# A change to a kernel

A Trainium2 kernel in Tile. Each change is traced through the code before it is run; then its result is given, and at the end why.

## The inputs

From the reference program:

~~~python
kernel_name = 'mk_prb_d2_jaxref_r8_d4d57d'
~~~

The reference program's inputs, by name, type and shape:

~~~text
L0_attn_X: float32 [8, 256, 128]
L0_attn_ln_g: float32 [128]
L0_attn_ln_b: float32 [128]
L0_attn_W_up1: float32 [256, 128]
L0_attn_conv_w: float32 [256, 1, 4]
L0_attn_conv_b: float32 [256]
L0_attn_W_ll: float32 [288, 256]
L0_attn_b_ll: float32 [288]
L0_attn_A_log: float32 [256, 16]
L0_attn_W_up2: float32 [256, 128]
L0_attn_W_down: float32 [128, 256]
L0_attn_b_down: float32 [128]
L0_ffn_Wr: float32 [128, 8]
L0_ffn_W1: float32 [8, 128, 512]
L0_ffn_b1: float32 [8, 512]
L0_ffn_W2: float32 [8, 512, 128]
L0_ffn_b2: float32 [8, 128]
L1_attn_Wq: float32 [8, 16, 16]
L1_attn_Wk: float32 [8, 16, 16]
L1_attn_Wv: float32 [8, 16, 16]
L1_attn_W1: float32 [128, 128]
L1_attn_W2: float32 [128, 128]
L1_attn_gn_w: float32 [128]
L1_attn_gn_b: float32 [128]
L1_ffn_Wr: float32 [128, 16]
L1_ffn_br: float32 [16]
L1_ffn_W1: float32 [16, 128, 512]
L1_ffn_b1: float32 [16, 512]
L1_ffn_W2: float32 [16, 512, 128]
L1_ffn_b2: float32 [16, 128]
~~~

## The kernel

This version passes the check below. Parts that the changes do not touch are left out, as marked.

~~~python
from contextlib import ExitStack
import concourse.bass as bass
import concourse.tile as tile
from concourse import mybir
from concourse.masks import make_identity
from concourse._compat import with_exitstack
F32 = mybir.dt.float32
I32 = mybir.dt.int32
BF16 = mybir.dt.bfloat16
AF = mybir.ActivationFunctionType
ALU = mybir.AluOpType
AX = mybir.AxisListType
PSUM = bass.MemoryType.PSUM
P = 128
NB = 8
L = 256
NT = NB * L
NC = NT // P
DM = 128
D = 256
ND = D // P
N = 16
K = 4
E0 = 8
CAP = 512
NS = CAP // P
LO = 32
HI = CAP // LO
DI = 512
NH = DI // P
E1 = 16
HEADS = 8
HD = DM // HEADS
EPS = 1e-5
BLK = 512
NBLK = NT // BLK
NG = 4
EXP_LN = 6
PADL = L + K - 1
SB = 3
BK = 64
T1 = 2 * NT // P + E1 - 1
ROW1 = DM + 2
WB = DI + NH * DM + NH
EDGES = L // BK - 1
CROW = 32
BCW = CROW + N
FRONT = 11
@with_exitstack
def block_kernel(ctx: ExitStack, tc: tile.TileContext, a: dict, out: bass.AP):
    nc = tc.nc
    def bc(ap, axis, n):
        shape = list(ap.shape)
        shape.insert(axis, n)
        return ap.unsqueeze(axis).to_broadcast(shape)
    const = ctx.enter_context(tc.tile_pool(name="const", bufs=1))
    dram = ctx.enter_context(tc.tile_pool(name="dram", bufs=1, space=bass.MemoryType.DRAM))
    xn_d = dram.tile([NT, DM + E0], F32, name="xn_d")
    acc_d = dram.tile([NT, DM], F32, name="acc_d")
    xs_d = dram.tile([T1 * P, ROW1], F32, name="xs_d")
    C_d = dram.tile([NB, N * L], F32, name="C_d")
    y_d = dram.tile([2 * NT + T1 * P, DM], F32, name="y_d")
    ident = const.tile([P, P], F32, name="ident")
    make_identity(nc, ident)
    ones = const.tile([P, P], F32, name="ones")
    nc.gpsimd.memset(ones, 1.0)
    triu = const.tile([P, P], F32, name="triu")
    nc.gpsimd.affine_select(
        out=triu, in_=ones, compare_op=ALU.is_gt, fill=0.0, base=0,
        pattern=[[1, P]], channel_multiplier=-1,
    )
    eye = const.tile([P, BK], F32, name="eye")
    nc.vector.tensor_reduce(
        eye, ident.rearrange("p (r j) -> p j r", j=BK), AX.X, ALU.add
    )
    step = const.tile([P, BK], F32, name="step")
    nc.vector.tensor_copy(step, eye)
    nc.vector.tensor_sub(step[:, 1:], step[:, 1:], eye[:, 0 : BK - 1])
    less = const.tile([P, BLK // BK], F32, name="less")
    nc.vector.tensor_scalar(less, eye[:, 0 : BLK // BK], -1.0, None, ALU.mult)
    ones_b = const.tile([P, P], BF16, name="ones_b")
    nc.vector.tensor_copy(ones_b, ones)
    triu_b = const.tile([P, P], BF16, name="triu_b")
    nc.vector.tensor_copy(triu_b, triu)
    eps_t = const.tile([P, 1], F32, name="eps_t")
    nc.gpsimd.memset(eps_t, EPS)
    iota_i = const.tile([P, P], I32, name="iota_i")
    nc.gpsimd.iota(iota_i, pattern=[[1, P]], base=0, channel_multiplier=0)
    iota_f = const.tile([P, P], F32, name="iota_f")
    nc.vector.tensor_copy(iota_f, iota_i)
    tok_i = const.tile([P, 2, NC], I32, name="tok_i")
    nc.gpsimd.iota(tok_i[:, 0, :], pattern=[[0, NC]], base=0, channel_multiplier=NC)
    nc.gpsimd.iota(tok_i[:, 1, :], pattern=[[1, NC]], base=0, channel_multiplier=0)
    tok_f = const.tile([P, 2, NC], F32, name="tok_f")
    nc.vector.tensor_copy(tok_f, tok_i)
    runs = const.tile([P, E0, NC], F32, name="runs")
    nc.gpsimd.memset(runs, 1.0)
    nc.gpsimd.memset(runs[:, :, 0:1], 0.0)
    runs1 = const.tile([P, E1, NC], F32, name="runs1")
    nc.gpsimd.memset(runs1, 1.0)
    nc.gpsimd.memset(runs1[:, :, 0:1], 0.0)
    zrow = const.tile([P, DM + 1], F32, name="zrow")
    nc.gpsimd.memset(zrow, 0.0)
    free_i = const.tile([P, T1], I32, name="free_i")
    nc.gpsimd.iota(free_i, pattern=[[P, T1]], base=2 * NT, channel_multiplier=1)
    xs_v = xs_d.rearrange("(t p) d -> p t d", p=P)
    unused = []
    rev_i = const.tile([P, E1], I32, name="rev_i")
    nc.gpsimd.iota(rev_i, pattern=[[-1, E1]], base=E1, channel_multiplier=0)
    rev_f = const.tile([P, E1], F32, name="rev_f")
    nc.vector.tensor_copy(rev_f, rev_i)
    def load(name, shape, src=None, pool=const):
        t = pool.tile(shape, F32, name=name + "_sb")
        tf = t.rearrange("p a b -> p (a b)") if src is not None and len(src.shape) < len(shape) else t
        nc.sync.dma_start(tf, a[name] if src is None else src)
        return t
    mid = ctx.enter_context(tc.tile_pool(name="mid", bufs=1))
    ypr = mid.tile([P, NC, DM], F32, name="ypr")
    def order(i, j):
        tc.add_manual_dep(
            i.ins, j.ins.name,
            mybir.DependencyInfo(mybir.DependencyClass.NoSync, mybir.DependencyReason.DATA),
            reason="order",
        )
    def after_all(i, *groups):
        for g in groups:
            for j in g:
                tc.add_manual_dep(
                    i.ins, j.ins.name,
                    mybir.DependencyInfo(mybir.DependencyClass.Sync, mybir.DependencyReason.DATA),
                    reason="rows by index",
                )
    with ExitStack() as l0:
        ET = mybir.EngineType
        l0.enter_context(tc.manual_schedule(engines={ET.PE, ET.Activation, ET.DVE, ET.Pool}))
        main = l0.enter_context(tc.tile_pool(name="main", bufs=1))
        ps_u = l0.enter_context(tc.tile_pool(name="ps_u", bufs=2, space=PSUM))
        ps_y = l0.enter_context(tc.tile_pool(name="ps_y", bufs=1, space=PSUM))
        ps_m = l0.enter_context(tc.tile_pool(name="ps_m", bufs=2, space=PSUM))
        py = ps_y.tile([P, 2, 2 * L], F32, name="py")
        pyv = py[:, :, 0:L].rearrange("p i (d l) -> p i d l", d=ND)
        tab = py[:, 0, L:]
        def bank(name, shape):
            return ps_m.tile(shape, F32, name=name, tag="m")
        def exp_and_ln():
            nc.scalar.add_instruction(
                mybir.InstLoadActFuncSet(
                    name=nc.get_next_instruction_name(), act_func_set_id=EXP_LN, ins=[], outs=[]
                )
            )
        dg = main.tile([P, ND, N, BK], F32, name="dg")
        sc = main.tile([P, E0, NC], F32, name="sc")
        XnT = main.tile([P, NB, PADL], F32, name="XnT")
        wcv = main.tile([P, K, D], F32, name="wcv")
        An = main.tile([P, ND, N], F32, name="An")
        rA = main.tile([P, ND, N], F32, name="rA")
        def load0(*args):
            return load(*args, pool=main)
        x = main.tile([P, NC, DM], F32, name="x", tag="c8")
        xv = a["x"].rearrange("(c p) d -> p c d", p=P)
        for q in range(4):
            nc.sync.dma_start(x[:, 4 * q : 4 * q + 4, :], xv[:, 4 * q : 4 * q + 4, :])
        alog = load0("alog", [P, ND, N], a["alog"].rearrange("(c p) n -> p c n", p=P))
        wup1 = load0("wup1", [P, D])
        conv_w = main.tile([P, K, D], F32, name="conv_w", tag="Cb", bufs=3)
        nc.sync.dma_start(
            conv_w.rearrange("p k d -> p (k d)"),
            a["conv_w"].rearrange("k d -> (k d)").partition_broadcast(P),
        )
        ln_g = load0("ln_g", [P, 1])
        ln_b = load0("ln_b", [P, 1])
        wr0 = load0("wr0", [P, E0])
        conv_b = load0("conv_b", [P, ND])
        NK = (1 << SB) - 1
        bits = main.tile([P, 30 // SB, NK], I32, name="bits")
        nc.sync.dma_start(
            bits.rearrange("p a b -> p (a b)"),
            a["bits"].rearrange("a b -> (a b)").partition_broadcast(P),
        )
        wup2 = load0("wup2", [P, D])
        wll = load0("wll", [P, ND, D + BCW], a["wll"].rearrange("(c p) e -> p c e", p=P))
        bll_d = load0("bll_d", [P, ND])
        bll_bc = load0("bll_bc", [BCW, 1])
        bdown = load0("bdown", [P, DM], a["bdown"].partition_broadcast(P))
        b1_0 = load0("b1_0", [P, E0, NH])
        wdown = main.tile([P, ND, 2, DM], F32, name="wdown_sb")
        for j in range(2):
            nc.sync.dma_start(
                wdown[j * BK : (j + 1) * BK],
                a["wdown"].rearrange("(c i p) e -> p c i e", p=BK, i=2),
            )
        b2x = load0("b2x", [P, NB, DM])
        st = main.tile([P, NC, 6], F32, name="st")
        mv = main.tile([P, NC, 2], F32, name="mv")
        sd = main.tile([P, NC], F32, name="sd")
        exp_and_ln()
        nc.scalar.activation(An, alog, AF.Exp)
        nc.scalar.activation(sd[:, 0:1], eps_t, AF.Sqrt)
        nc.gpsimd.memset(XnT[:, :, 0 : K - 1], 0.0)
        for c in range(NC):
            if c == 8:
                nc.vector.tensor_scalar(An, An, -1.0, None, ALU.mult)
                nc.vector.reciprocal(rA, An)
            nc.vector.bn_stats(st[:, c, :], x[:, c, :])
            nc.vector.bn_aggr(mv[:, c, :], st[:, c, :])
        nc.scalar.activation(sd, mv[:, :, 1], AF.Sqrt, bias=eps_t)
        for dc in range(ND):
            for n in range(0, N, 8):
                nc.gpsimd.tensor_tensor(
                    dg[:, dc, n : n + 8], bc(eye, 1, 8), bc(rA[:, dc, n : n + 8], 2, BK), ALU.mult
                )
        nc.gpsimd.tensor_tensor(wcv, bc(wup1, 1, K), conv_w, ALU.mult)
        rs = main.tile([P, NC], F32, name="rs")
        nc.vector.reciprocal(rs, sd)
        vi = main.tile([P, NC], F32, name="vi")
        nc.vector.tensor_mul(vi, mv[:, :, 1], rs)
        nc.vector.tensor_mul(vi, vi, rs)
        nc.scalar.activation(vi, vi, AF.Sqrt, bias=eps_t)
        nm = main.tile([P, NC], F32, name="nm")
        nc.vector.scalar_tensor_tensor(nm, mv[:, :, 0], -1.0, rs, ALU.mult, ALU.mult)
        xn = main.tile([P, NC, DM], F32, name="xn", tag="d8")
        xh = main.tile([P, NC, DM], F32, name="xh", tag="a8")
        def normalize(c):
            nc.vector.tensor_scalar(
                xn[:, c, :], x[:, c, :], mv[:, c, 0:1], rs[:, c : c + 1], ALU.subtract, ALU.mult
            )
        normalize(0)
        nc.vector.reciprocal(vi, vi)
        rv = main.tile([P, NC], F32, name="rv")
        nc.vector.tensor_mul(rv, rs, vi)
        nc.vector.tensor_mul(nm, nm, vi)
        xnT = main.tile([P, NT], F32, name="xnT", tag="b8")
        pts = {}
        def transposes(h, lo, src, nm_):
            if lo == 0:
                pts[h, nm_] = ps_u.tile([P, 8, P], F32, name=f"pt_{nm_}{h}", tag="u")
            for j in range(lo, lo + 4):
                nc.tensor.transpose(pts[h, nm_][:, j, :], src[:, 8 * h + j, :], ident)
        for h in range(2):
            for g in range(2):
                q = 2 * h + g
                cols = slice(q * BLK, (q + 1) * BLK)
                for c in range(4 * q, 4 * q + 4):
                    nc.scalar.activation(
                        xh[:, c, :], x[:, c, :], AF.Identity,
                        bias=nm[:, c : c + 1], scale=rv[:, c : c + 1],
                    )
                    if c:
# ... lines 249 to 251 left out
                nc.scalar.activation(
                    XnT[:, 2 * q : 2 * q + 2, K - 1 :],
                    pts[h, "xh"][:, 4 * g : 4 * g + 4, :].rearrange("p (b j) l -> p b (j l)", j=2),
                    AF.Identity, bias=ln_b, scale=ln_g,
                )
                nc.vector.tensor_copy(
                    xnT[:, cols], pts[h, "xn"][:, 4 * g : 4 * g + 4, :].rearrange("p j l -> p (j l)")
                )
        xn_dv = xn_d.rearrange("(p c) d -> p c d", p=P)
        nc.sync.dma_start(xn_dv[:, :, 0:DM], xn)
        xm = {}
        gate, delta, xT, BT, xE = {}, {}, {}, {}, {}
        def front(q):
            cols = slice(q * BLK, (q + 1) * BLK)
            win = slice(2 * q, 2 * q + 2)
            xq = main.tile([P, ND, BLK], F32, name=f"xm{q}", tag="xm", bufs=2)
            gq = main.tile([P, 2, ND, 2, P], F32, name=f"gate{q}", tag="gate", bufs=2)
            xm[q], gate[q] = xq, gq
            for dc in range(ND):
                for h in range(2):
                    pu = bank(f"pu{dc}_{h}_{q}", [P, L])
                    for k in range(K):
                        nc.tensor.matmul(
                            pu, wcv[:, k, dc * P : (dc + 1) * P], XnT[:, 2 * q + h, k : k + L],
                            start=(k == 0), stop=(k == K - 1),
                        )
                    nc.scalar.activation(
                        xq[:, dc, h * L : (h + 1) * L], pu, AF.Silu if q == 0 else AF.Identity,
                        bias=conv_b[:, dc : dc + 1],
                    )
                    yield
            for i in range(2):
                pg = bank(f"pg{i}_{q}", [P, ND, 2, P])
                for dc in range(ND):
                    for j in range(2):
                        nc.tensor.matmul(
                            pg[j * BK : (j + 1) * BK, dc],
                            wup2[:, dc * P + i * BK : dc * P + (i + 1) * BK],
                            XnT[:, win, K - 1 + j * P : K - 1 + (j + 1) * P],
                            start=True, stop=True,
                        )
                if q == 0:
                    nc.scalar.activation(gq[:, i], pg, AF.Silu)
                else:
                    nc.scalar.copy(gq[:, i], pg)
            yield
            if q:
                for f in (
                    xq.rearrange("p d l -> p (d l)"), gq.rearrange("p i d b l -> p (i d b l)")
                ):
                    nc.scalar.activation(f, f, AF.Silu)
            exp_and_ln()
            dq = main.tile([P, ND, BLK], F32, name=f"delta{q}", tag="delta", bufs=2)
            z = main.tile([P, ND, BLK], F32, name=f"z{q}", tag="z")
            w = main.tile([P, ND, BLK], F32, name=f"w{q}", tag="w")
            delta[q] = dq
            for dc in range(ND):
                pd = bank(f"pd{dc}_{q}", [P, BLK])
                for kc in range(ND):
                    nc.tensor.matmul(
                        pd, wll[:, kc, dc * P : (dc + 1) * P], xq[:, kc, :],
                        start=(kc == 0), stop=(kc == ND - 1),
                    )
                nc.scalar.activation(dq[:, dc, :], pd, AF.Relu, bias=bll_d[:, dc : dc + 1])
                nc.scalar.activation(z[:, dc, :], pd, AF.Abs, bias=bll_d[:, dc : dc + 1])
                yield
            nc.scalar.activation(z, z, AF.Exp, scale=-1.0)
            nc.scalar.activation(w, z, AF.Identity, bias=ones[:, 0:1])
            pb = bank(f"pbc{q}", [BCW, BLK])
            for kc in range(ND):
                nc.tensor.matmul(
                    pb, wll[:, kc, D:], xq[:, kc, :], start=(kc == 0), stop=(kc == ND - 1)
                )
            BC = main.tile([BCW, BLK], F32, name=f"BC{q}", tag="BC")
            nc.scalar.activation(BC, pb, AF.Identity, bias=bll_bc)
            CB = main.tile([N, BLK], F32, name=f"CB{q}", tag="CB")
            nc.scalar.copy(CB, BC[CROW:])
            nc.sync.dma_start(
                C_d[2 * q : 2 * q + 2].rearrange("b (n l) -> n b l", l=L),
                BC[CROW:, :].rearrange("n (b l) -> n b l", l=L),
            )
            yield
            nc.vector.tensor_mul(CB, CB, BC[0:N])
            nc.vector.scalar_tensor_tensor(z, w, -1.0, z, ALU.add, ALU.subtract)
            nc.scalar.activation(w, w, AF.Ln)
            BTq = main.tile([P, 8, N + 2], F32, name=f"BT{q}", tag="BT", bufs=2)
            BT[q] = BTq
            pbt = bank(f"pbt{q}", [P, 8, N + 2])
            own = [(slice(0, BK), slice(2, N + 2)), (slice(BK, P), slice(0, N))]
            for rows, at in own:
                for j in range(8):
                    nc.tensor.matmul(
                        pbt[rows, j, at], BC[0:N, j * BK : (j + 1) * BK], ident[0:N, 0:N],
                        start=True, stop=True,
                    )
            for rows, at in own:
                nc.scalar.copy(BTq[rows, :, at], pbt[rows, :, at])
            pe = bank(f"pe{q}", [P, D + N])
            ends = [slice(r * BK, r * BK + BLK // BK) for r in range(2)]
            at = slice(BK - 1, L - BK, BK)
            for kc in range(ND + 1):
                for rows in ends:
                    xw = (xq[:, kc] if kc < ND else BC[0:N])[:, BK - 1 :: BK]
                    nc.tensor.matmul(
                        pe[rows, kc * P : min((kc + 1) * P, D + N)], xw,
                        ident if kc < ND else ident[0:N, 0:N], start=True, stop=True,
                    )
            xe = main.tile([P, D + N], F32, name=f"xe{q}", tag="xe", bufs=2)
            be = main.tile([P, 2, N, EDGES], F32, name=f"be{q}", tag="be", bufs=2)
            for rows in ends:
                nc.scalar.copy(xe[rows], pe[rows])
            for rows in ends:
                nc.gpsimd.tensor_tensor(
                    be[rows],
                    bc(less[rows].rearrange("p (b e) -> p b e", b=2)[:, :, 0:EDGES], 2, N),
                    bc(xe[rows, D:], 1, 2).unsqueeze(3).to_broadcast([BLK // BK, 2, N, EDGES]),
                    ALU.mult,
                )
            xE[q] = xe, be
            for i in range(2):
                px = bank(f"pxT{q}_{i}", [P, 2, D])
                for c in range(2):
                    for kc in range(ND):
                        nc.tensor.transpose(
                            px[:, c, kc * P : (kc + 1) * P],
                            xq[:, kc, (2 * i + c) * P : (2 * i + c + 1) * P], ident,
                        )
                b = 2 * q + i
                xTb = main.tile([P, 2, D], F32, name=f"xT{b}", tag="xT", bufs=3)
                xSb = main.tile([P, 2, D], F32, name=f"xS{b}", tag="xS", bufs=3)
                nc.scalar.copy(xTb, px)
                nc.sync.dma_start(xSb[0:BK], xTb[BK:P])
                nc.sync.dma_start(xSb[BK:P], xTb[0:BK])
                xT[b] = xTb, xSb
                if i == 0:
                    nc.gpsimd.tensor_sub(dq, dq, z)
                    yield
            nc.vector.tensor_add(dq, dq, w)
            complete.add(q)
            yield
            if q == 0:
                pr = bank("prA", [N, D])
                for dc in range(ND):
                    nc.tensor.transpose(pr[:, dc * P : (dc + 1) * P], rA[:, dc, :], ident)
                nc.scalar.activation(rAT, pr, AF.Copy, scale=-1.0)
            for dc in range(ND):
                pq = bank(f"pq{dc}_{q}", [P, BLK])
                nc.tensor.matmul(
                    pq, rAT[:, dc * P : (dc + 1) * P], CB, start=True, stop=True
                )
                nc.vector.tensor_mul(xq[:, dc, :], pq, xq[:, dc, :])
# ... lines 403 to 408 left out
        rAT = main.tile([N, D], F32, name="rAT")
        idx = main.tile([P, E0, NS], I32, name="idx")
        gs = main.tile([P, E0, NS], F32, name="gs")
        GT = main.tile([P, P], F32, name="GT")
# ... lines 413 to 416 left out
        def small(name, dt=F32, **kw):
            return main.tile([P, E0, NC], dt, name=name, **kw)
        def search():
            for i in range(30 // SB):
# ... lines 421 to 423 left out
                ge = main.tile([P, NK, E0, NC], BF16, name=f"ge{i}", tag="ge")
# ... lines 425 to 427 left out
                cp = main.tile([P, NK, E0], BF16, name=f"cp{i}", tag="cp", bufs=2)
# ... lines 429 to 436 left out
                keep = main.tile([P, NK, E0], I32, name=f"keep{i}", tag="keep", bufs=2)
                nc.vector.tensor_scalar(keep, pc, CAP - 0.5, None, ALU.is_ge)
                m = main.tile([P, E0], I32, name=f"m{i}", tag="m", bufs=2)
# ... lines 440 to 444 left out
            def before(v, inc, tag):
                pp = bank(f"pp_{tag}", [P, E0, NC])
                ppf = pp.rearrange("p e c -> p (e c)")
                nc.tensor.matmul(ppf, triu, v.rearrange("p e c -> p (e c)"), start=True, stop=False)
                nc.tensor.matmul(ppf, ones, inc.rearrange("p e c -> p (e c)"), start=False, stop=True)
                return pp
            def runs_before(v, tag):
                inc = small(f"inc_{tag}", tag="inc")
                nc.vector.tensor_tensor_scan(
                    inc.rearrange("p e c -> p (e c)"), runs.rearrange("p e c -> p (e c)"),
                    v.rearrange("p e c -> p (e c)"), 0.0, ALU.mult, ALU.add,
                )
                nc.vector.tensor_sub(inc, inc, v)
                return inc
# ... lines 459 to 463 left out
            cgt = main.tile([P, E0], F32, name="cgt")
# ... lines 465 to 470 left out
            room = main.tile([P, E0], F32, name="room")
# ... lines 472 to 477 left out
            G = main.tile([P, 2, NB, E0], F32, name="G", tag="rr")
# ... lines 479 to 499 left out
        def select(e):
            ol = main.tile([P, NC, LO], BF16, name=f"ol{e}", tag="ol")
# ... lines 502 to 504 left out
            oh = main.tile([P, NC, HI], F32, name=f"oh{e}", tag="oh")
# ... lines 506 to 508 left out
            rr = main.tile([P, NC, 2, HI], BF16, name=f"rr{e}", tag="rr")
# ... lines 510 to 518 left out
            tk = main.tile([P, 2, NS], I32, name=f"tk{e}", tag="tk", bufs=2)
# ... lines 520 to 524 left out
            xg = main.tile([P, NS, DM + E0], F32, name=f"xg{e}", tag="xg", bufs=2)
# ... lines 526 to 536 left out
            if e % 4 == 0:
                XgT[e // 4] = main.tile(
# ... lines 539 to 558 left out
        def experts():
            w12 = {}
            def weights(e):
                w1 = main.tile([P, DI], F32, name=f"w1_{e}", tag="w1", bufs=2)
                nc.sync.dma_start(w1, a["w1_0"][e])
                w2 = main.tile([P, NH, DM], F32, name=f"w2_{e}", tag="w2", bufs=2)
                nc.sync.dma_start(w2, a["w2_0"][e].rearrange("(c p) m -> p c m", p=P))
                w12[e] = w1, w2
            weights(0)
            late = None
            for e in range(E0):
# ... lines 570 to 572 left out
                ht = main.tile([P, NH, CAP], F32, name=f"ht{e}", tag=("c8", "d8")[e % 2])
# ... lines 574 to 592 left out
                for s in range(NS):
# ... lines 594 to 599 left out
                    oc = main.tile([P, DM], F32, name=f"oc{e}_{s}", tag="oc", bufs=4)
# ... lines 601 to 608 left out
        PER = len(units) // NB
        Bd, Cb, pys, U, ab, hh = {}, {}, {}, {}, {}, {}
        def spread_c(b, g):
            t = main.tile([P, NG, L], F32, name=f"Cb{b}_{g}", tag="Cb", bufs=3)
            nc.sync.dma_start(
                t.rearrange("p n l -> p (n l)"),
                C_d[b, g * NG * L : (g + 1) * NG * L].partition_broadcast(P),
            )
            Cb[b, g] = t
        def spread_b(b, g):
            t = main.tile([P, 4, 2, BK], F32, name=f"Bd{b}_{g}", tag="Bd", bufs=3)
            j = 4 * (b % 2)
            engine = nc.gpsimd if 4 * b + g < 6 else nc.vector
            for i in range(2):
                w = slice(2 * i, 2 * i + 2)
                engine.tensor_tensor(
                    t[:, w], step.unsqueeze(1).unsqueeze(1).to_broadcast([P, 2, 2, BK]),
                    bc(BT[b // 2][:, j + 2 * i : j + 2 * i + 2, NG * g + 2 : NG * g + 4], 3, BK),
                    ALU.mult,
                )
            Bd[b, g] = t
        def x_times_b(k):
            b, g, dc = units[k]
            U[k] = ps_u.tile([P, NG, L], F32, name=f"u{k}", tag="u")
            for c in range(2):
                for half in range(2):
                    for r in range(2):
                        rows = slice(r * BK, (r + 1) * BK)
                        t0 = c * P + half * BK
                        nc.tensor.matmul(
                            U[k][:, 2 * r : 2 * r + 2, t0 : t0 + BK],
                            xT[b][r ^ half][rows, c, dc * P : (dc + 1) * P],
                            Bd[b, g][rows, 2 * c + half],
                            start=(c == 0 and half == 0), stop=False,
                        )
            for r in range(2):
                rows = slice(r * BK, r * BK + BLK // BK)
                n = NG * g + 2 * r
                nc.tensor.matmul(
                    U[k][:, 2 * r : 2 * r + 2, BK:L:BK], xE[b // 2][0][rows, dc * P : (dc + 1) * P],
                    xE[b // 2][1][rows, b % 2, n : n + 2, :], start=False, stop=True,
                )
        def decays(k):
            b, g, dc = units[k]
            assert b // 2 in complete
            ab[k] = main.tile([P, NG, L], F32, name=f"ab{k}", tag="ab", bufs=3)
            for n in range(NG):
                nc.scalar.activation(
                    ab[k][:, n, :], delta[b // 2][:, dc, (b % 2) * L : (b % 2 + 1) * L], AF.Exp,
                    scale=An[:, dc, g * NG + n : g * NG + n + 1],
                )
        def steps(k):
            hh[k] = main.tile([P, NG, L], F32, name=f"h{k}", tag="h", bufs=4)
            for n in range(NG):
                i = nc.vector.tensor_tensor_scan(
                    hh[k][:, n, :], U[k][:, n, :], ab[k][:, n, :], 0.0, ALU.add, ALU.mult
                )
            return i
        def times_c(k, w):
            b, g, dc = units[k]
            nc.gpsimd.tensor_mul(hh[k][:, w], hh[k][:, w], Cb[b, g][:, w])
        def sums(k):
            b, g, dc = units[k]
            assert b // 2 in surplus
            for n in range(-1 if g == 0 else 0, NG):
                for i, j in ((0, 0), (1, 1), (0, 1), (1, 0)):
                    rows, cols = slice(i * BK, (i + 1) * BK), slice(j * BK, (j + 1) * BK)
                    if n < 0:
                        w, t0 = eye[rows, :], (b % 2) * L + j * P
                        src = xm[b // 2][rows, dc, t0 : t0 + P]
                    else:
                        w, src = dg[rows, dc, g * NG + n, :], hh[k][rows, n, j * P : (j + 1) * P]
                    nc.tensor.matmul(
                        pyv[cols, i, dc, :], w, src, start=(n < 0 and dc == 0),
                        stop=(k % PER == PER - 1 and n == NG - 1),
                    )
        def gated(b):
            t = gate[b // 2][:, :, :, b % 2, :]
            nc.vector.tensor_mul(t, pyv, t)
        def down(b):
            po = [bank(f"pyo{b}_{j}", [P, DM]) for j in range(2)]
            for d in range(ND):
                for i in range(2):
                    for j in range(2):
                        rows = slice(j * BK, (j + 1) * BK)
                        nc.tensor.matmul(
                            po[j], gate[b // 2][rows, i, d, b % 2, :], wdown[rows, d, i, :],
                            start=(d == 0 and i == 0), stop=False,
                        )
            for j in range(2):
                rows = slice(j * BK, (j + 1) * BK)
                nc.tensor.matmul(po[j], GT[rows, :], b2x[rows, b, :], start=False, stop=True)
            for j in range(2):
                nc.scalar.copy(ypr[:, 2 * b + j, :], po[j])
        pl = bank("pl", [P, NC, E0])
        for c in range(NC):
            nc.tensor.matmul(
                pl[:, c, :], xnT[:, c * P : (c + 1) * P], wr0, start=True, stop=True
            )
        mx = main.tile([P, NC], F32, name="mx")
        nc.vector.tensor_reduce(mx, pl, AX.X, ALU.max)
        ex = main.tile([P, NC, E0], F32, name="ex")
        nc.vector.tensor_tensor(ex, pl, bc(mx, 2, E0), ALU.subtract)
        exp_and_ln()
        nc.scalar.activation(ex, ex, AF.Exp)
        sm = main.tile([P, NC], F32, name="sm")
        nc.vector.tensor_reduce(sm, ex, AX.X, ALU.add)
        nc.vector.reciprocal(sm, sm)
        nc.vector.tensor_mul(ex, ex, bc(sm, 2, E0))
        nc.sync.dma_start(xn_dv[:, :, DM:], ex)
        nc.vector.tensor_copy(sc, ex.rearrange("p c e -> p e c"))
        nc.vector.memset(thr, 0)
        find = search()
        next(find)
        front0 = front(0)
        for i in range(FRONT - 1):
            next(front0)
            if i % 2 and i < 10:
                next(find)
        spread_c(0, 0)
        spread_b(0, 0)
        spread_b(0, 1)
        decays(0)
        x_times_b(0)
        decays(1)
        def base():
            for h in range(4):
                t = x[:, 4 * h : 4 * h + 4, :]
                nc.gpsimd.tensor_add(t, t, xn[:, 4 * h : 4 * h + 4, :])
                yield
                nc.gpsimd.tensor_add(t, t, bc(bdown, 1, 4))
                yield
            acc0.append(nc.sync.dma_start(acc_d.rearrange("(p c) d -> p c d", p=P), x))
        acc0 = []
        running = [front0, find, base()]
        START = {0: front(1), 16: front(2), 32: front(3)}
        SEL0 = None
        parts = 0
        chains, fronts = [], []
        chosen = 0
        PACE = 5
        work = experts()
        for k in range(len(units) + 4):
            if k in START:
                fronts = [START[k]]
                first_unit = k + 16
                running.insert(0, START[k])
            if k < len(units):
                if k >= PER + 2 and (k - 2) % PER == 0:
                    gated((k - 2) // PER - 1)
                b, g, dc = units[k]
                scanned = steps(k)
            downs = PER + 4 <= k < len(units) and (k - 4) % PER == 0
            part = None
            hidden = parts % 5 == 0 and parts // 5 in ready and not downs
            if parts % 5:
                part = next(work, None)
# ... lines 766 to 777 left out
            if k + 2 < len(units):
                decays(k + 2)
                if dc == 0:
                    spread_c(*units[k + 2][0:2])
            if k + 4 < len(units) and dc == 0:
                spread_b(*units[k + 4][0:2])
            if k < len(units):
                if k >= PER + 4 and (k - 4) % PER == 0:
                    down((k - 4) // PER - 1)
            elif k == len(units) + 1:
                gated(NB - 1)
            elif k == len(units) + 2:
                down(NB - 1)
            for t in list(running):
                if t in chains and part == "hidden":
                    continue
                if t in fronts:
                    late = k + 15 - fronts.count(t) > first_unit
                    if (downs or part == "hidden") and not late:
                        continue
                    fronts.append(t)
                if next(t, 0) == 0:
                    running.remove(t)
                    if t is find:
                        SEL0 = k + 1
            if SEL0 is not None and k >= SEL0 and (k - SEL0) % PACE == 0 and chosen < E0:
                t = select(chosen)
                chains.append(t)
# ... lines 806 to 808 left out
            if k == 20:
                i = nc.sync.dma_start(xs_v[:, :, 0 : DM + 1], bc(zrow, 1, T1))
                after_all(i, [scanned])
                unused.append(i)
            if k == 40:
                with nc.allow_non_contiguous_dma(reason="one word of each row"):
                    unused.append(
                        nc.sync.dma_start(xs_v[:, :, DM + 1 :], free_i.bitcast(F32).unsqueeze(2))
                    )
        for _ in work:
# ... lines 819 to 824 left out
    main = l1.enter_context(tc.tile_pool(name="main1", bufs=1))
    work = l1.enter_context(tc.tile_pool(name="work1", bufs=2))
    ps_a = l1.enter_context(tc.tile_pool(name="ps_a", bufs=6, space=PSUM))
    ps_r = l1.enter_context(tc.tile_pool(name="ps_r", bufs=2, space=PSUM))
    def bank1(name, shape):
        return ps_a.tile(shape, F32, name=name, tag="a")
    x1 = main.tile([P, NC, DM], F32, name="x1")
    accv = acc_d.rearrange("(p c) d -> p c d", p=P)
    quarter = [slice(4 * q, 4 * q + 4) for q in range(4)]
    for qs in quarter:
        after_all(nc.sync.dma_start(x1[:, qs, :], accv[:, qs, :]), added)
    wr1 = load("wr1", [P, E1])
    br1 = load("br1", [P, E1], a["br1"].partition_broadcast(P))
    wq = [load(f"wq{g}", [P, P]) for g in range(2)]
    wk = [load(f"wk{g}", [P, P]) for g in range(2)]
# ... lines 840 to 847 left out
    vz = [main.tile([P, 4, HEADS, 2 * HD], F32, name=f"vz{i}") for i in range(2)]
    for t in vz:
        nc.gpsimd.memset(t, 0.0)
    xk = main.tile([P, NC, 2, ROW1], F32, name="xk")
    for k in range(2):
        nc.gpsimd.iota(
            xk[:, :, k, DM + 1].bitcast(I32), pattern=[[1, NC]], base=k * NT,
            channel_multiplier=NC,
        )
    xn = xk[:, :, 0, 0:DM]
    st = main.tile([P, NC, 6], F32, name="st1")
    mv = main.tile([P, NC, 2], F32, name="mv1")
    sd = main.tile([P, NC], F32, name="sd1")
    rs = main.tile([P, NC], F32, name="rs1")
    xnT = main.tile([P, NT], F32, name="xn1T")
    pw = bank1("pw", [P, P])
    nc.tensor.matmul(pw, wvT, cen, start=True, stop=True)
    wv = const.tile([P, P], F32, name="wv")
    nc.scalar.copy(wv, pw)
    nc.scalar.activation(sd[:, 0:1], eps_t, AF.Sqrt)
    pl = bank1("pl1", [P, NC, E1])
    def deviation(q):
        qs = quarter[q]
        nc.vector.tensor_add(x1[:, qs, :], x1[:, qs, :], ypr[:, qs, :])
        for c in range(4 * q, 4 * q + 4):
            nc.vector.bn_stats(st[:, c, :], x1[:, c, :])
        for c in range(4 * q, 4 * q + 4):
            nc.vector.bn_aggr(mv[:, c, :], st[:, c, :])
        nc.scalar.activation(sd[:, qs], mv[:, qs, 1], AF.Sqrt, bias=eps_t)
    def normal(q):
        qs = quarter[q]
        nc.vector.reciprocal(rs[:, qs], sd[:, qs])
        pt = bank1(f"pt1_{q}", [P, BLK])
        for c in range(4 * q, 4 * q + 4):
            nc.vector.tensor_scalar(
                xn[:, c, :], x1[:, c, :], mv[:, c, 0:1], rs[:, c : c + 1],
                ALU.subtract, ALU.mult,
            )
        for j in range(4):
            nc.tensor.transpose(pt[:, j * P : (j + 1) * P], xn[:, 4 * q + j, :], ident)
        nc.scalar.copy(xnT[:, q * BLK : (q + 1) * BLK], pt)
    def logits(q):
        for c in range(4 * q, 4 * q + 4):
            nc.tensor.matmul(
                pl[:, c, :], xnT[:, c * P : (c + 1) * P], wr1, start=True, stop=True
            )
    deviation(0)
# ... lines 895 to 902 left out
    decay = main.tile([P, HEADS, 3 * P], F32, name="decay_sb")
# ... lines 904 to 906 left out
    def project_qk(q, g):
        for nm, w in (("q", wq[g]), ("k", wk[g])):
            t = main.tile([P, BLK], F32, name=f"{nm}T{g}_{q}", tag=f"{nm}T{g}", bufs=2)
            pq = bank1(f"p{nm}{g}_{q}", [P, BLK])
            nc.tensor.matmul(pq, w, xnT[:, q * BLK : (q + 1) * BLK], start=True, stop=True)
            nc.scalar.copy(t, pq)
            qk[q, nm, g] = t
    def project_v(q):
        pv = bank1(f"pv{q}", [P, 4, DM])
        for j in range(4):
            c = 4 * q + j
            nc.tensor.matmul(pv[:, j, :], xnT[:, c * P : (c + 1) * P], wv, start=True, stop=True)
        for g in range(2):
            nc.scalar.copy(
                vz[q % 2].rearrange("p c (i g) e -> p c i g e", g=2)[:, :, :, g, g * HD : (g + 1) * HD],
                pv.rearrange("p c (i g e) -> p c i g e", g=2, e=HD)[:, :, :, g, :],
            )
    pr = main.tile([P, NC, E1], F32, name="pr")
    nc.vector.tensor_add(pr, pl, bc(br1, 1, NC))
    mx = main.tile([P, NC], F32, name="mx1")
# ... lines 927 to 931 left out
    sm = main.tile([P, NC], F32, name="sm1")
# ... lines 933 to 935 left out
    sg = main.tile([P, NT], F32, name="sg")
# ... lines 937 to 941 left out
    left = main.tile([P, NC, E1], F32, name="left")
    hits = []
    for k in range(2):
# ... lines 945 to 947 left out
        hit = main.tile([P, NC, E1], F32, name=f"hit{k}")
# ... lines 949 to 970 left out
    def decayed(b, g, ps):
        sts = []
        for i in range(4):
            t = work.tile([P, 3 * P], F32, name=f"st{b}_{g}_{i}", tag="st", bufs=8)
            done = nc.vector.tensor_mul(t, ps[i], decay[:, 2 * i + g, :])
            sts.append(t)
        if 4 <= 2 * b + g - 1 + 4 < AHEAD:
            weights(2 * b + g + 3, done)
        return sts
    def values(b, g, sts, pret):
        b0 = (b % 2) * L
        z = vz[(b // 2) % 2]
        for part in range(2):
            for i in range(4):
                cols = slice(part * 2 * P, (part + 2) * P if part == 0 else 3 * P)
                nc.tensor.matmul(
                    pret[32 * i : 32 * i + 32, b0 + part * P : b0 + L],
                    z[:, 2 * (b % 2) + part, 2 * i + g, :], sts[i][:, cols],
                    start=(g == 0 and part == 0), stop=(g == 1 and part == 1),
                )
    def norm(q, pret):
        cols = slice(q * BLK, (q + 1) * BLK)
        sq = work.tile([P, BLK], F32, name=f"sq{q}", tag="sq", bufs=2)
        nc.scalar.activation(sq, pret, AF.Square)
        rt = work.tile([P, BLK], F32, name=f"rt{q}", tag="rt", bufs=2)
# ... lines 996 to 999 left out
        nc.scalar.activation(sq, pvar, AF.Sqrt, bias=eps_t)
# ... lines 1001 to 1016 left out
    mark = main.tile([P, E1, NC], F32, name="mark")
# ... lines 1018 to 1020 left out
    mark_b = main.tile([P, E1, NC], BF16, name="mark_b")
    nc.vector.tensor_copy(mark_b, mark)
    inc = main.tile([P, E1, NC], F32, name="inc1")
# ... lines 1024 to 1027 left out
    last_b = main.tile([P, E1], BF16, name="last_b")
    nc.vector.tensor_copy(last_b, inc[:, :, NC - 1])
    exc_b = main.tile([P, E1, NC], BF16, name="exc_b")
# ... lines 1031 to 1042 left out
    tl_i = main.tile([P, E1], I32, name="tl_i")
    nc.vector.tensor_scalar(tl_i, pn, float(P - 1), None, ALU.add)
    nc.vector.tensor_scalar(tl_i, tl_i, 7, None, ALU.logical_shift_right)
    tl = main.tile([P, E1], F32, name="tl")
    nc.vector.tensor_copy(tl, tl_i)
    end = main.tile([P, E1], F32, name="end")
    nc.vector.tensor_tensor_scan(end, ones[:, 0:E1], tl, 0.0, ALU.mult, ALU.add)
    base = main.tile([P, E1], F32, name="base")
    nc.vector.tensor_sub(base, end, tl)
    place = main.tile([P, E1, NC], F32, name="place")
# ... lines 1053 to 1056 left out
    for k in range(2):
        nc.vector.tensor_mul(hits[k], hits[k], place.rearrange("p e c -> p c e"))
        t = main.tile([P, NC], I32, name=f"pos{k}")
# ... lines 1060 to 1063 left out
    tb = main.tile([P, T1, E1], F32, name="tb")
    nc.vector.tensor_tensor(tb, bc(end, 1, T1), bc(iota_f[:, 0:T1], 2, E1), ALU.is_le)
    bank_f = main.tile([P, T1], F32, name="bank_f")
    nc.vector.tensor_reduce(bank_f, tb, AX.X, ALU.add)
    bank_i = main.tile([P, T1], I32, name="bank_i")
# ... lines 1069 to 1081 left out
    gt1 = main.tile([P, NC, E1], F32, name="gt1")
    nc.vector.tensor_mul(gt1, pr, mark.rearrange("p e c -> p c e"))
    gT = main.tile([E1, NT], F32, name="gT")
    def gate_rows(q):
        pt = bank1(f"pgt{q}", [E1, BLK])
        for j in range(4):
            nc.tensor.transpose(pt[:, j * P : (j + 1) * P], gt1[:, 4 * q + j, :], ident)
        nc.scalar.copy(gT[:, q * BLK : (q + 1) * BLK], pt)
    G = 4
    AHEAD = 12
    xt, ws, xTs, hids = {}, {}, {}, {}
    def rows(g):
        n = min(G, T1 - G * g)
        t = work.tile([P, G, ROW1], F32, name=f"xt{g}", tag="xt", bufs=4)
        after_all(nc.sync.dma_start(t[:, 0:n, :], xs_v[:, G * g : G * g + n, :]), unused, sent)
        xt[g] = t
    def weights(t, after=None):
        w = work.tile([P, WB], F32, name=f"wb{t}", tag="wb", bufs=AHEAD)
        b = nc.sync.value_load(bank_i[0:1, t : t + 1], min_val=0, max_val=E1 - 1)
        i = nc.sync.dma_start(w, a["bank"][bass.ds(b, 1)].rearrange("o p d -> (o p) d"))
        if after is not None:
            after_all(i, [after])
        ws[t] = w
    put = []
    def tile_in(t):
        pt = bank1(f"pxt{t}", [P, P])
        nc.tensor.transpose(pt, xt[t // G][:, t % G, 0:DM], ident)
        xTs[t] = work.tile([P, P], F32, name=f"xT{t}", tag="xT", bufs=3)
        nc.vector.tensor_copy(xTs[t], pt)
    def tile_hidden(t):
# ... lines 1112 to 1117 left out
        hids[t] = work.tile([P, NH, P], F32, name=f"hid{t}", tag="hid", bufs=3)
# ... lines 1119 to 1123 left out
    def tile_out(t):
        w, xr = ws[t], xt[t // G][:, t % G, :]
        py = bank1(f"py1_{t}", [P, DM])
# ... lines 1127 to 1131 left out
        yo = work.tile([P, DM], F32, name=f"yo{t}", tag="yo", bufs=4)
# ... lines 1133 to 1144 left out
    BEFORE = 11
    AT = {11: 3, 12: 10, 13: 18, 14: 26, 15: 34}
    prets = {}
    posts = []
    def advance():
        for p in list(posts):
            if next(p, 0) == 0:
                posts.remove(p)
    def group(i):
        q, j = divmod(i, 4)
        if j == 0:
            prets[q] = ps_r.tile([P, BLK], F32, name=f"pret{q}", tag="r")
# ... lines 1157 to 1168 left out
    waiting = []
    def last_values(i):
        if waiting:
            values(*waiting.pop())
            if i % 4 == 0:
                posts.append(norm(i // 4 - 1, prets[i // 4 - 1]))
                next(posts[-1])
    def tiles(t):
        if t < T1:
            tile_hidden(t)
        if t + 2 < T1:
            tile_in(t + 2)
        if t:
            tile_out(t - 1)
            if t - 1 + AHEAD < T1:
                weights(t - 1 + AHEAD)
            if t % G == 0 and t // G + 3 < -(-T1 // G):
                rows(t // G + 3)
    for i in range(BEFORE):
# ... lines 1188 to 1194 left out
    for t in range(T1 + 1):
        if nxt < 2 * NB and t == AT[nxt]:
            group(nxt)
            nxt += 1
        elif nxt == 2 * NB and t == 38:
            last_values(2 * NB)
        elif nxt == 2 * NB and t > 39:
            advance()
        tiles(t)
# ... lines 1204 to 1207 left out
    for q in range(4):
        y = work.tile([P, WB], F32, name=f"y{q}", tag="wb", bufs=AHEAD)
        y = y[:, 0 : 8 * DM].rearrange("p (k c d) -> p k c d", k=2, c=4)
        for k in range(2):
            after_all(nc.sync.dma_start(y[:, k], yv[:, k, quarter[q], :]), put)
        xq = x1[:, quarter[q], :]
        for k in range(2):
            nc.vector.tensor_add(xq, xq, y[:, k])
        nc.sync.dma_start(ov[:, quarter[q], :], xq)
def _decay():
    import numpy as np
    lin = np.linspace(np.log(1.0 / 512.0), np.log(1.0 / 32.0), HEADS)
    gammas = (1.0 - np.exp(lin)).astype(np.float32).astype(np.float64)
    diff = np.arange(L)[None, :] - np.arange(P)[:, None]
    d = np.where(
        diff[None] >= 0, gammas[:, None, None] ** np.maximum(diff, 0)[None], 0.0
    ).astype(np.float32)
    return np.ascontiguousarray(np.concatenate([d, d[:, :, :P]], axis=2).transpose(1, 0, 2))
def _columns(v, *lead):
    import numpy as np
    v = np.asarray(v)
    v = v.reshape(*v.shape[:-1], -1, P)
    return np.ascontiguousarray(np.moveaxis(v, -1, 0))
def _heads(w, spread):
    import numpy as np
    w = np.asarray(w)
    bd = np.zeros((P, P), w.dtype)
    for h in range(HEADS):
        if spread is None:
            bd[h * HD : (h + 1) * HD, h * HD : (h + 1) * HD] = w[h]
        elif h % 2 == spread:
            c = 32 * (h // 2)
            bd[h * HD : (h + 1) * HD, c : c + HD] = w[h]
    return bd
def _blocks(v):
    import numpy as np
    v = np.asarray(v)
    t = np.zeros((2, NB, E0, NB, DM), v.dtype)
    for b in range(NB):
        t[:, b, :, b, :] = v
    return t.reshape(P, NB, DM)
def _mean():
    import numpy as np
    return np.kron(np.eye(HEADS), np.full((HD, HD), 1.0 / HD)).astype(np.float32)
def _banks(w1, b1, w2):
    import numpy as np
    w1, b1, w2 = np.asarray(w1), np.asarray(b1), np.asarray(w2)
    w2 = w2.reshape(E1, NH, P, DM).transpose(0, 2, 1, 3).reshape(E1, P, NH * DM)
    return np.ascontiguousarray(
        np.concatenate([w1, w2, b1.reshape(E1, NH, P).transpose(0, 2, 1)], axis=2)
    )
def _layout(i):
    import numpy as np
    c = lambda v: np.ascontiguousarray(np.asarray(v))
    t = lambda v: np.ascontiguousarray(np.asarray(v).T)
    wll, bll = np.asarray(i["L0_attn_W_ll"]), np.asarray(i["L0_attn_b_ll"])
    return {
        "x": c(i["L0_attn_X"]).reshape(NT, DM),
        "ln_g": c(i["L0_attn_ln_g"]).reshape(DM, 1),
        "ln_b": c(i["L0_attn_ln_b"]).reshape(DM, 1),
        "wup1": t(i["L0_attn_W_up1"]),
        "wup2": t(i["L0_attn_W_up2"]),
        "conv_w": t(c(i["L0_attn_conv_w"]).reshape(D, K)),
        "bits": np.array(
            [[(k + 1) << (30 - SB * (j + 1)) for k in range((1 << SB) - 1)] for j in range(30 // SB)],
            np.int32,
        ),
        "conv_b": _columns(i["L0_attn_conv_b"]),
        "wll": np.ascontiguousarray(
            np.concatenate([t(wll[: D + N]), np.zeros((D, CROW - N), np.float32), t(wll[D + N :])], 1)
        ),
        "bll_d": _columns(bll[:D]),
        "bll_bc": np.concatenate(
            [bll[D : D + N], np.zeros(CROW - N, np.float32), bll[D + N :]]
        ).reshape(BCW, 1),
        "b2x": _blocks(i["L0_ffn_b2"]),
        "alog": c(i["L0_attn_A_log"]),
# ... lines 1285 to 1298 left out
        "w2a": c(i["L1_attn_W2"]),
        "gn_w": c(i["L1_attn_gn_w"]).reshape(DM, 1),
        "gn_b": c(i["L1_attn_gn_b"]).reshape(DM, 1),
        "decay": _decay(),
        "wr1": c(i["L1_ffn_Wr"]),
        "br1": c(i["L1_ffn_br"]),
        "bank": _banks(i["L1_ffn_W1"], i["L1_ffn_b1"], i["L1_ffn_W2"]),
        "b2_1": c(i["L1_ffn_b2"]),
    }
def kernel(**inputs):
# ... lines 1309 to 1312 left out
    for name, v in _layout(inputs).items():
        arrays[f"in_{name}_dram"] = v
        args[name] = nc.dram_tensor(
            f"in_{name}_dram", v.shape, mybir.dt.from_np(v.dtype), kind="ExternalInput"
        ).ap()
    out = nc.dram_tensor("out_0_dram", (NT, DM), F32, kind="ExternalOutput").ap()
    with tile.TileContext(nc) as tc:
        block_kernel(tc, args, out)
    r = _run(nc, [arrays], core_ids=[0])
    return r.results[0]["out_0_dram"].reshape(NB, L, DM)
~~~

## The check

Each version is built for the chip and then run in the instruction-level simulator with its race detector on. The run must end, and the outputs must be finite and agree with the reference within bounds. A version can fail by a data race, a semaphore race, a deadlock, NaN or inf, wrong values, a read of memory that it has not written, or a refusal by the build. The simulator fills memory that was never written with NaN and refuses most reads of bytes that still belong to an earlier tile. Tile gives a tile its slot at its first write; tiles of one tag take their slots in the order in which the code first writes them, while other ready work may be reordered; a deadlock over slots is found when the kernel is built.

## Change 1, to the kernel above

~~~diff
--- before.py
+++ after.py
@@ -45,7 +45,7 @@
 EDGES = L // BK - 1
 CROW = 32
 BCW = CROW + N
-FRONT = 11
+FRONT = 9
 @with_exitstack
 def block_kernel(ctx: ExitStack, tc: tile.TileContext, a: dict, out: bass.AP):
     nc = tc.nc
@@ -151,7 +151,6 @@
         dg = main.tile([P, ND, N, BK], F32, name="dg")
         sc = main.tile([P, E0, NC], F32, name="sc")
         XnT = main.tile([P, NB, PADL], F32, name="XnT")
-        wcv = main.tile([P, K, D], F32, name="wcv")
         An = main.tile([P, ND, N], F32, name="An")
         rA = main.tile([P, ND, N], F32, name="rA")
         def load0(*args):
@@ -162,11 +161,7 @@
             nc.sync.dma_start(x[:, 4 * q : 4 * q + 4, :], xv[:, 4 * q : 4 * q + 4, :])
         alog = load0("alog", [P, ND, N], a["alog"].rearrange("(c p) n -> p c n", p=P))
         wup1 = load0("wup1", [P, D])
-        conv_w = main.tile([P, K, D], F32, name="conv_w", tag="Cb", bufs=3)
-        nc.sync.dma_start(
-            conv_w.rearrange("p k d -> p (k d)"),
-            a["conv_w"].rearrange("k d -> (k d)").partition_broadcast(P),
-        )
+        conv_w = load0("conv_w", [P, ND, K], a["conv_w"].rearrange("(c p) k -> p c k", p=P))
         ln_g = load0("ln_g", [P, 1])
         ln_b = load0("ln_b", [P, 1])
         wr0 = load0("wr0", [P, E0])
@@ -209,7 +204,6 @@
                 nc.gpsimd.tensor_tensor(
                     dg[:, dc, n : n + 8], bc(eye, 1, 8), bc(rA[:, dc, n : n + 8], 2, BK), ALU.mult
                 )
-        nc.gpsimd.tensor_tensor(wcv, bc(wup1, 1, K), conv_w, ALU.mult)
         rs = main.tile([P, NC], F32, name="rs")
         nc.vector.reciprocal(rs, sd)
         vi = main.tile([P, NC], F32, name="vi")
@@ -267,19 +261,28 @@
             xq = main.tile([P, ND, BLK], F32, name=f"xm{q}", tag="xm", bufs=2)
             gq = main.tile([P, 2, ND, 2, P], F32, name=f"gate{q}", tag="gate", bufs=2)
             xm[q], gate[q] = xq, gq
+            pus = {}
+            def taps(dc):
+                to, u = (t.rearrange("p (b l) -> p b l", l=L) for t in (xq[:, dc, :], pus.pop(dc)))
+                for j in range(1, K):
+                    nc.vector.scalar_tensor_tensor(
+                        to[:, :, j:], u[:, :, 0 : L - j], conv_w[:, dc, K - 1 - j : K - j],
+                        to[:, :, j:], ALU.mult, ALU.add,
+                    )
             for dc in range(ND):
-                for h in range(2):
-                    pu = bank(f"pu{dc}_{h}_{q}", [P, L])
-                    for k in range(K):
-                        nc.tensor.matmul(
-                            pu, wcv[:, k, dc * P : (dc + 1) * P], XnT[:, 2 * q + h, k : k + L],
-                            start=(k == 0), stop=(k == K - 1),
-                        )
-                    nc.scalar.activation(
-                        xq[:, dc, h * L : (h + 1) * L], pu, AF.Silu if q == 0 else AF.Identity,
-                        bias=conv_b[:, dc : dc + 1],
-                    )
-                    yield
+                pus[dc] = bank(f"pu{dc}_{q}", [P, BLK])
+                nc.tensor.matmul(
+                    pus[dc], wup1[:, dc * P : (dc + 1) * P], XnT[:, win, K - 1 :],
+                    start=True, stop=True,
+                )
+                nc.scalar.activation(
+                    xq[:, dc, :], pus[dc], AF.Identity,
+                    bias=conv_b[:, dc : dc + 1], scale=conv_w[:, dc, K - 1 :],
+                )
+                if dc:
+                    taps(dc - 1)
+                yield
+            taps(ND - 1)
             for i in range(2):
                 pg = bank(f"pg{i}_{q}", [P, ND, 2, P])
                 for dc in range(ND):
@@ -291,9 +294,13 @@
                             start=True, stop=True,
                         )
                 if q == 0:
+                    if i == 0:
+                        nc.scalar.activation(xq[:, 0, :], xq[:, 0, :], AF.Silu)
                     nc.scalar.activation(gq[:, i], pg, AF.Silu)
                 else:
                     nc.scalar.copy(gq[:, i], pg)
+            if q == 0:
+                nc.scalar.activation(xq[:, 1, :], xq[:, 1, :], AF.Silu)
             yield
             if q:
                 for f in (
@@ -723,7 +730,7 @@
         front0 = front(0)
         for i in range(FRONT - 1):
             next(front0)
-            if i % 2 and i < 10:
+            if i in (1, 2, 3, 5, 7):
                 next(find)
         spread_c(0, 0)
         spread_b(0, 0)
@@ -792,7 +799,7 @@
                 if t in chains and part == "hidden":
                     continue
                 if t in fronts:
-                    late = k + 15 - fronts.count(t) > first_unit
+                    late = k + FRONT + 4 - fronts.count(t) > first_unit
                     if (downs or part == "hidden") and not late:
                         continue
                     fronts.append(t)
@@ -1267,7 +1274,7 @@
         "ln_b": c(i["L0_attn_ln_b"]).reshape(DM, 1),
         "wup1": t(i["L0_attn_W_up1"]),
         "wup2": t(i["L0_attn_W_up2"]),
-        "conv_w": t(c(i["L0_attn_conv_w"]).reshape(D, K)),
+        "conv_w": c(i["L0_attn_conv_w"]).reshape(D, K),
         "bits": np.array(
             [[(k + 1) << (30 - SB * (j + 1)) for k in range((1 << SB) - 1)] for j in range(30 // SB)],
             np.int32,
~~~

### Trace

1. Hunks in order.
 - `FRONT` 11 → 9.
 - The tile `wcv` goes.
 - `conv_w` leaves tag "Cb" and becomes a `load0` tile [128, 2, 4].
 - The Pool product that made `wcv` goes.
 - In `front`, four accumulating matmuls per half become one matmul per `dc` into a whole-bank `pus[dc]` (tag "m", bufs=2). It is read by ACT and by three DVE ops in `taps`.
 - For q == 0 the Silu of `xq` moves next to the gates.
 - The `find` cadence becomes `i in (1, 2, 3, 5, 7)`.
 - The constant 15 in `late` becomes `FRONT + 4`.
 - The host array `conv_w` is no longer transposed.

2. Arithmetic of the convolution. The old tap k multiplied `XnT[..., k : k + L]`, and token l sits at column K-1+l, so tap k saw token l+k-3. The new ACT op writes `conv_w[3]*u + conv_b`. For j=1, `to[:, :, 1:]` adds `u[:, :, 0:255]` times `conv_w[2]`, which is token l-1 under tap 2. For j=3, `to[:, :, 3:]` adds `u[:, :, 0:253]` under tap 0. The first tokens lack the older terms, as with the zero pad. The split "p (b l)" with l=256 keeps the two batches of a block apart. The values agree.

3. Host layout and load. The array is now (256, 4), and "(c p) k -> p c k" gives [128, 2, 4]. In `load`, `len(src.shape) < len(shape)` is 3 < 3, false, so `tf` is the tile itself. Channel c*128+p lands in partition p, column c, which matches output partition p of the matmul with `wup1[:, dc*P : ...]`. `conv_w[:, dc, K-1:]` and `conv_w[:, dc, K-1-j : K-j]` are both [128, 1], legal pointer scalars in SBUF.

4. Are any readers of the removed names left? `wcv` was read only in the replaced matmuls. `wup1` is loaded before use. Tag "Cb" keeps its `spread_c` tiles of 4 KiB each, the same size as the old `conv_w` tile, so the slots do not change size. SBUF use falls.

5. Is the matmul legal? The moving operand `XnT[:, win, K-1:]` is [128, 2, 256], 512 fp32 columns. The output is [128, 512], 2048 bytes, exactly one bank. The Trainium skill allows at most 512 output columns in one bank, and this fits. The two shapes differ in form but have equal counts, and both reach the engine as separate access patterns. No printed line shows a builder check on the form, so a refusal is not established; a small doubt remains. `start=True, stop=True` opens no second group in that bank.

6. Are the DVE ops legal? `scalar_tensor_tensor` takes `u` from PSUM, a [P, 1] scalar from SBUF and `to` from SBUF. The Trainium skill says a VectorE instruction may take only one tensor input from PSUM, and there is one. The output is the same region as the third operand, element for element, so no element is read after a shifted write. j=2 reads what j=1 wrote; that read after write on one tile is tracked by Tile, as is ACT's write of `xq` before j=1. ACT and DVE do not meet in one bank: the DVE read of `pus[dc]` waits for the ACT op that read it, through `xq`. ACT on `pus[1]` beside `taps(0)` on `pus[0]` is two banks.

7. Does the longer hold on tag "m" deadlock? `pus[0]` is written in step 0 and last read by `taps(0)` in step 1, after `pus[1]` has been written. So both slots are occupied at one moment inside step 1, and one is held across each of the first two yields. Step 1 needs one free slot, and step 2 calls `taps(1)` before `pg`. A user that needs one slot at a time can use the other. The danger is a user that needs two slots, or one that keeps a bank across its own yield.

8. The printed two-slot user is `down`: `po[0]` and `po[1]` are both written before either copy. With PER = 64/8 = 8 it runs at k = 12, 20, 28, 36, 44, 52, 60, and last at k = 66. Fronts start at 0, 16 and 32. Front 2 runs steps 0, 1, 2 at k = 16, 17, 18, and front 3 at 32, 33, 34, so the hold is gone before k = 20 and 36. A skip occurs for `part == "hidden"`. `hidden` needs `parts % 5 == 0`; if `parts` rises by one a trip, at most one trip in five is hidden, pushing step 2 to 19 or 35. That is still before `down`, though lines 766 to 777 are left out. Front 1 at k = 0 to 2 is far from k = 12.

9. `find` in the prologue. One `next(find)` runs before `front0`. At i=0 there is no `find`, at i=1 `pus[1]` and `taps(0)` come first, then `find` with one slot held, then i=2 frees it. The loop calls `find` five times, as the old `i % 2 and i < 10` did (1, 3, 5, 7, 9), so the main loop begins at the same place in `find`. Lines 429 to 436, 459 to 477 and most of `select` are left out, so a bank kept across a yield there cannot be excluded. The printed `before` takes one bank per call. `down` between two `select` steps already demands both slots, which argues against chains parking a bank.

10. Yield counts. New `front`: 2 for `dc`, 1 after the gates, 2 for `pd`, 1 after `BC`, 1 in the `pxT` loop, 1 after `complete.add(q)`: 8, equal to FRONT-1. The old count was 4+1+2+1+1+1 = 10, equal to 11-1. So `complete` holds 0 before `decays(0)`, and `BT[0]` and `xT[0]` exist before `spread_b(0, 0)` and `x_times_b(0)`.

11. Deadlines for later fronts. With s trips since the start and n steps done, `late` is s+13-(1+n) > 16, that is s-n > 4. The eighth step (n=7) is forced at s=12, ahead of `decays` of the first unit at s=14. `BT` appears in the seventh step (n=6), forced at s=11, ahead of `spread_b` at s=12. The old constant with two more steps gave the same trips.

12. Silu for q == 0. `taps(1)` is issued before the gate loop, so both halves of `xq` are complete before `xq[:, 0, :]` and `xq[:, 1, :]` are activated. `exp_and_ln()` follows after the yield. For q > 0 the full-tile Silu after the yield comes later than the taps too. The first reader, `pd`, is after both.

13. Weighing. Values, operands and step counts close on printed lines. The riskiest new access is the read of `pus[dc]` by `taps` after a yield, with tag "m" at two slots. It is closed for `down` by the starts 16 and 32 against k = 20 and 36, and left slightly open by the unseen bodies of `search` and `select`. A deadlock would rank first among the remaining doubts, then a refusal of the matmul's unequal shapes. The forecast is that the version passes.

Verdict before the run: it passes the check (chance of passing: 82 in 100).

### Result

The version deadlocked.

~~~text
DeadlockException: Deadlock detected!
Tile w2_2_1900 (needed by I-1901, InstDMACopy from kernel.py::572) is waiting for a slot of tag 'w2' of pool 'main' (bufs=2); all of that tag's slots are held by w2_0_1486, w2_1_1490.
Tile w1_3_2280 (needed by I-2281, InstDMACopy from kernel.py::570) is waiting for a slot of tag 'w1' of pool 'main' (bufs=2); all of that tag's slots are held by w1_1_1488, w1_2_1898.
Tile gate2_1579 (needed by I-1711, InstTensorCopy from kernel.py::301) is waiting for a slot of tag 'gate' of pool 'main' (bufs=2); all of that tag's slots are held by gate0_350, gate1_575.
Tile po0_3_1736 (needed by I-1737, InstMatmult from kernel.py::603) is waiting for a slot of tag 'm' of pool 'ps_m' (bufs=2); all of that tag's slots are held by pg0_2_1706, pg1_2_1712.
Tile Cb3_1_2122 (needed by I-2123, InstDMACopy from kernel.py::620) is waiting for a slot of tag 'Cb' of pool 'main' (bufs=3); all of that tag's slots are held by Cb2_2_1698, Cb2_3_1854, Cb3_0_1986.
If the tiles on a line above must be live at the same time, raise bufs= for their tag or give some of them another tag.
  line 1326, in kernel: with tile.TileContext(nc) as tc:
~~~

## Trying a fix

The `gate` line is the root: `gate2` is first written by `nc.scalar.copy(gq[:, i], pg)`, and both slots belong to `gate0` and `gate1`. `gate0` is read last by `down(1)`, issued at k = 20. Front 2 starts at k = 16. Four convolution yields used to put its gates at k = 20, where `downs` skips the front, so at 21 at the earliest. Two yields put them at 18, or 19 after one skip. The copy therefore waits for `down(1)`, while `pg0_2` and `pg1_2` fill tag `m` and stop `po0_3`, likely an expert product ahead of `down(1)` on TensorE. The w1, w2 and Cb lines follow. Front 3 repeats it: gates at 34, `down(3)` at 36. The gates must come after `down`. Two yields after `taps(ND - 1)` do that with no bank of the convolution held; a start two trips later would hold `pus` across `down`, and a third gate slot costs 4 KiB.

~~~diff
--- before.py
+++ after.py
@@ -284,4 +284,7 @@
                 yield
             taps(ND - 1)
+            if q:
+                yield
+                yield
             for i in range(2):
                 pg = bank(f"pg{i}_{q}", [P, ND, 2, P])
@@ -800,5 +803,5 @@
                     continue
                 if t in fronts:
-                    late = k + FRONT + 4 - fronts.count(t) > first_unit
+                    late = k + FRONT + 6 - fronts.count(t) > first_unit
                     if (downs or part == "hidden") and not late:
                         continue
~~~

Fronts 1 to 3 take ten steps again and `late` has 9 + 6 = 15, so gates come no earlier than k = 21 and 37, and the later tiles keep the original trips. Front 0 still takes eight steps, matching `FRONT - 1`. No space is added. What remains is `pus` held across two yields beside unseen `select` and expert code; front 3 has not been reached in the failing build. That risk looks modest. Chance of passing: 85 in 100.

The patched version passed the check.

The run confirms that with the two yields the build orders fronts 2 and 3 and the outputs agree; the patched version was not run on a chip. The new constant in `late` was not tested apart from the yields. The patch cures the fault for the check. It gives up the two steps that the change had saved in fronts 1 to 3; front 0 and the convolution keep the change. Calling `po0_3` an expert product rests on left-out lines, as the try's "likely" says.

## Why change 1 failed

The rule that decides this comes from `manual_schedule` and the two slots of tag `gate`: an engine listed in its `engines=` takes its instructions in the order in which the code issues them. A first write that waits for a slot holds up what is issued behind it on such an engine, and keeps the operands that it is to read. The slot's last reader must need neither. Here the waiting copy kept `pg0_2` in its bank of tag `m`, and `down(1)` needs two banks of that tag. Issuing the write, together with the matmuls that fill its operands, after that reader, and after the work which the reader needs, is enough.

Before the change, the four convolution yields kept the gates of fronts 2 and 3 behind that reader: they fell at k = 20 and 36 at the earliest, and a trip calls `down` before it steps the fronts. The skip on `downs` only moved them one trip further.

On a chip. The build stops while the instructions are being ordered, so no program exists and nothing reaches a chip.

The trace in hindsight. Step 8 went wrong. It says "the hold is gone before k = 20 and 36", but it followed only the `pus` banks. The third step, which frees them, at once asks for the `m` slots for `pg`, and neither of these can be freed until the new gate tile has a slot. Step 7's list of dangers is too short for the same reason: it leaves out a bank whose reader waits for a slot of another tag.

No step visited `gq = main.tile(... tag="gate", bufs=2)`. Step 11 checked only that a front ends early enough, never that a step may come too early. Both trips could be had from printed lines: the reader in `down(b)` from the loop, and the third step from `START`.

Step 13's "closed for `down`" falls with step 8. The `search` and `select` doubts that it ranked are not what the message reports. The remaining counts, 8 against 10 steps and the forced trips, hold.

To carry over. When a change removes yields from a generator that is interleaved with a hand-ordered loop, recompute the trip of each first write into a rotating tag. Check it against the trip that issues the last reader of the slot it reuses, and against the order within a trip, and not only against its consumers' deadlines. Where the write comes first, ask whether that reader needs anything that the waiting write holds up.
